# A change to a kernel

A Trainium2 kernel in raw Bass. Each change is traced through the code before it is run; then its result is given, and at the end why.

## The inputs

From the reference program:

~~~python
kernel_name = 'mk_adj_ffn_d1_adj_r2_10da6a'
_drawn_inputs = setup_inputs
def setup_inputs(seed: int=0):
    np.random.seed(seed)
    _w = jnp.asarray
    def _rec_inputs():
        import jax
        import jax.numpy as jnp
        _gk = jax.random.key(seed)
        x = -0.0002928 + 1 * jax.random.normal(jax.random.fold_in(_gk, 1), (128, 64, 128), jnp.float32)
        _a = jax.random.bernoulli(jax.random.fold_in(_gk, 2), 0.125, (64, 64))
        _a = jnp.logical_or(_a, jnp.swapaxes(_a, -1, -2))
        _a = jnp.logical_or(_a, jnp.eye(64, dtype=bool))
        adj = _a.astype(jnp.int32)
        return (x, adj)
    x, adj = _rec_inputs()
    def _L0_gnn_setup():
        import jax, jax.numpy as jnp
        import numpy as np
        ALPHA = 0.2
        key = jax.random.key(seed)
        k1, k2, k3, k4 = jax.random.split(key, 4)
        B, N, Din, Dout = (8, 1024, 128, 128)
        h = jax.random.normal(k1, (B, N, Din), dtype=jnp.float32)
        adj = jax.random.randint(k2, (N, N), 0, 2, dtype=jnp.int32)
        w_bound = float(np.sqrt(6.0 / (Din + Dout)))
        a_bound = float(np.sqrt(6.0 / (2 * Dout + 1)))
        W = jax.random.uniform(k3, (Din, Dout), dtype=jnp.float32, minval=-w_bound, maxval=w_bound)
        a = jax.random.uniform(k4, (2 * Dout, 1), dtype=jnp.float32, minval=-a_bound, maxval=a_bound)
        return {'h': h, 'adj': adj, 'W': W, 'a': a}
    _L0_gnn_all = _L0_gnn_setup()
    _L0_gnn_in = {k: v for k, v in _L0_gnn_all.items() if k in ('W', 'a')}
    del _L0_gnn_all
    def _L0_ffn_setup():
        import jax, jax.numpy as jnp
        import numpy as np
        B, S, D, H, E, K = (8, 4096, 128, 512, 8, 2)
        key = jax.random.key(seed)
        ks = jax.random.split(key, 7)
        s_in = 1.0 / np.sqrt(D)
        s_hid = 1.0 / np.sqrt(H)
        return {'x': jax.random.normal(ks[0], (B, S, D), dtype=jnp.float32), 'Wg': jax.random.uniform(ks[1], (E, D), jnp.float32, -s_in, s_in), 'bg': jax.random.uniform(ks[2], (E,), jnp.float32, -s_in, s_in), 'W1': jax.random.uniform(ks[3], (E, H, D), jnp.float32, -s_in, s_in), 'b1': jax.random.uniform(ks[4], (E, H), jnp.float32, -s_in, s_in), 'W2': jax.random.uniform(ks[5], (E, D, H), jnp.float32, -s_hid, s_hid), 'b2': jax.random.uniform(ks[6], (E, D), jnp.float32, -s_hid, s_hid)}
    _L0_ffn_all = _L0_ffn_setup()
    _L0_ffn_in = {k: v for k, v in _L0_ffn_all.items() if k in ('Wg', 'bg', 'W1', 'b1', 'W2', 'b2')}
    del _L0_ffn_all
    return {'x': x, 'adj': adj, 'L0_gnn_W': _L0_gnn_in['W'], 'L0_gnn_a': _L0_gnn_in['a'], 'L0_ffn_Wg': _L0_ffn_in['Wg'], 'L0_ffn_bg': _L0_ffn_in['bg'], 'L0_ffn_W1': _L0_ffn_in['W1'], 'L0_ffn_b1': _L0_ffn_in['b1'], 'L0_ffn_W2': _L0_ffn_in['W2'], 'L0_ffn_b2': _L0_ffn_in['b2']}
def setup_inputs(seed=0):
    import zlib
    import numpy as np
    out = dict(_drawn_inputs(seed))
    spreads = {}
    factors = {'L0_ffn_b1': 4.006, 'L0_ffn_b2': 3.186}
    for name, (base, spread) in spreads.items():
        noise = np.random.default_rng([zlib.crc32(name.encode()), seed]).standard_normal(out[name].shape)
        drawn = base * np.exp(spread * noise) if base else spread * noise
        out[name] = jnp.asarray(drawn.astype(out[name].dtype))
    for name, factor in factors.items():
        out[name] = (out[name] * factor).astype(out[name].dtype)
    return out
~~~

## The kernel

This version passes the check below. Parts that the changes do not touch are left out, as marked.

~~~python
import concourse.bass as bass
from concourse import mybir
from contextlib import ExitStack
F32 = mybir.dt.float32
F32R = mybir.dt.float32r
BF16 = mybir.dt.bfloat16
I32 = mybir.dt.int32
U32 = mybir.dt.uint32
ALU = mybir.AluOpType
ACT = mybir.ActivationFunctionType
AX = mybir.AxisListType.X
P = 128
NODES = 64
TOKENS = 128 * NODES
D = 128
H = 512
E = 8
SUB = 4
GROUP = SUB * P
GROUPS = TOKENS // GROUP
HC = H // P
WEIGHT, ID = D, D + 1
ROW = D + 2
CAP = TOKENS + GROUP
EPS = 1e-5
SLOPE = 0.2
BATCHES = [slice(0, 1), slice(1, 4), slice(4, 8), slice(8, 12), slice(12, GROUPS)]
BATCH = 4
FULL = TOKENS // GROUP
BUFS = 4
QUADS = 7
POOL_SUMS = 4
EARLY_SUMS = 6
STAGES = 5
MASKED = -1e30
META = 4
FIRST = 1
C_IDENT = 0
C_BEFORE = C_IDENT + P
C_EXPERT = C_BEFORE + P
C_BASE = C_EXPERT + 2 * SUB * E
C_TOKEN = C_BASE + SUB * E
C_PAD = C_TOKEN + 2 * SUB
C_FULL = C_PAD + SUB
C_END = C_FULL + FULL
def shape_constants(np):
    c = np.zeros((P, C_END), np.float32)
    c[:, C_IDENT:C_IDENT + P] = np.eye(P)
    c[:, C_BEFORE:C_BEFORE + P] = np.triu(np.ones((P, P)), 1)
    c[:, C_EXPERT:C_BASE] = np.tile(np.arange(E), 2 * SUB)
    c[:, C_BASE:C_TOKEN] = np.tile(np.arange(E) * CAP, SUB)
    for k in range(2):
        c[:, C_TOKEN + k * SUB:C_TOKEN + (k + 1) * SUB] = (np.arange(P)[:, None] * SUB + np.arange(SUB)[None, :]
                                                           + k * TOKENS - GROUP)
    c[:, C_PAD:C_FULL] = 2 * TOKENS + np.arange(P)[:, None] * SUB + np.arange(SUB)[None, :]
    c[:, C_FULL:C_END] = GROUP * (np.arange(FULL) + 1)
    return c
def gnn_moe_kernel(nc, x, adj, w, wt, a, wg_t, bg, w1_t, b1_t, w2_t, b2_t, consts, out):
    ctx = ExitStack()
    with ctx:
        def sb(name, shape, dt=F32):
            return ctx.enter_context(nc.sbuf_tensor(name, shape, dt))
        def sem(name):
            return ctx.enter_context(nc.semaphore(name))
        slots = nc.dram_tensor("expert_slots", [E * CAP, ROW], F32, kind="Internal").ap()
        moe_rows = nc.dram_tensor("moe_rows", [2 * TOKENS + GROUP, D], F32, kind="Internal").ap()
        moe_groups = moe_rows[0:2 * TOKENS, :].rearrange("(k g p s) d -> k g p (s d)", k=2, s=SUB, p=P)
        x_groups = x.rearrange("(g s p) d -> g p s d", s=SUB, p=P)
        out_groups = out.rearrange("(g s p) d -> g p s d", s=SUB, p=P)
        cst = sb("cst", [P, C_END])
        ident = cst[:, C_IDENT:C_IDENT + P]
        expert_no = cst[:, C_EXPERT:C_BASE].rearrange("p (k s e) -> p k s e", k=2, s=SUB)
        ident_b = sb("ident_b", [P, P], BF16)
        before_b = sb("before_b", [P, P], BF16)
        ones_b = sb("ones_b", [P, P], BF16)
        minus_half = sb("minus_half", [P, BATCH, SUB])
        act_scratch = sb("act_scratch", [P, 1])
        pool_scratch = sb("pool_scratch", [P, 1])
        w_sb = sb("w_sb", [P, D])
        wt_sb = sb("wt_sb", [P, D])
        a_sb = sb("a_sb", [P, 2])
        a_rep = sb("a_rep", [P, 2, P])
        w_a = sb("w_a", [P, 2, P])
        adj_i = sb("adj_i", [P, P], I32)
        mask_b = sb("mask_b", [P, SUB, P], BF16)
        wg_sb = sb("wg_sb", [P, E])
        bg_sb = sb("bg_sb", [P, E])
        b1_sb = sb("b1_sb", [P, E, HC])
        b2_sb = sb("b2_sb", [P, E])
        w1_raw = sb("w1_raw", [P, E, H])
        w2_raw = sb("w2_raw", [P, E, HC, D])
        w1_hi = sb("w1_hi", [P, E, H], F32R)
        w1_lo = sb("w1_lo", [P, E, H], F32R)
        w2_hi = sb("w2_hi", [P, E, HC, D], F32R)
        w2_lo = sb("w2_lo", [P, E, HC, D], F32R)
        pad_rows = sb("pad_rows", [P, SUB, ROW])
        x_all = sb("x_all", [P, GROUPS, SUB, D])
        bn1 = sb("bn1", [P, BATCH, SUB, 6])
        mv1 = sb("mv1", [P, GROUPS, SUB, 2])
        var1 = sb("var1", [P, GROUPS, SUB])
        rstd1 = sb("rstd1", [P, GROUPS, SUB])
        bn2 = sb("bn2", [P, SUB, 6])
        mv2 = sb("mv2", [P, SUB, 2])
        var2 = sb("var2", [P, SUB])
        rstd2 = sb("rstd2", [P, SUB])
        shift = sb("shift", [P, SUB])
        xn1 = sb("xn1", [P, SUB, D])
        xn1_t = sb("xn1_t", [P, GROUP])
        z = sb("z", [P, SUB, P])
        wh = sb("wh", [P, SUB, D])
        score = sb("score", [P, SUB, P])
        smax = sb("smax", [P, SUB])
        neg_max = sb("neg_max", [P, SUB])
        prob = sb("prob", [P, SUB, P])
        psum_row = sb("psum_row", [P, SUB])
        prob_t = sb("prob_t", [P, SUB, P])
        inv_sum = sb("inv_sum", [P, SUB])
        hrelu = sb("hrelu", [P, SUB, D])
        hexp = sb("hexp", [P, SUB, D])
        u = sb("u", [P, SUB, D])
        xr = sb("xr", [P, SUB, D])
        xn2 = [sb(f"xn2_{q}", [P, SUB, D]) for q in range(2)]
        rows = [sb(f"rows{q}", [P, 2, SUB, ROW]) for q in range(2)]
        xn2_t = sb("xn2_t", [P, GROUP])
        logit = sb("logit", [P, SUB, E])
        top = sb("top", [P, SUB, 8])
        top_i = sb("top_i", [P, SUB, 8], U32)
        gap = sb("gap", [P, SUB])
        gap_e = sb("gap_e", [P, SUB])
        gap_1 = sb("gap_1", [P, SUB])
        top_f = sb("top_f", [P, 2, SUB])
        above = sb("above", [P, SUB])
        chosen = sb("chosen", [P, 2, SUB, E])
        chosen_b = sb("chosen_b", [P, SUB, E], BF16)
        base = sb("base", [P, SUB, E])
        rank = sb("rank", [P, SUB, E])
        slot_p = sb("slot_p", [P, 2, SUB, E])
        slot_i = [sb(f"slot_i{q}", [P, 2 * SUB], I32) for q in range(2)]
        token_f = sb("token_f", [P, 2, SUB])
        count_f = sb("count_f", [P, GROUPS + 1, E])
        count_i = sb("count_i", [P, E], I32)
        blocks_f = sb("blocks_f", [P, E])
        blocks_i = sb("blocks_i", [P, E], I32)
        blocks_r = sb("blocks_r", [P, E])
        blocks_m = sb("blocks_m", [P, E])
        ones8 = sb("ones8", [P, E])
        until_f = sb("until_f", [P, E])
        until_i = sb("until_i", [P, E + 2], I32)
        late_f = sb("late_f", [P, GROUPS // 2 - 1])
        late_i = sb("late_i", [P, GROUPS // 2 - 1], I32)
        pairs_f = sb("pairs_f", [P, 1])
        short = sb("short", [P, FULL, 2, GROUPS // 2])
        due_f = sb("due_f", [P, FULL, 2])
        due_i = sb("due_i", [P, FULL, 2], I32)
        xs = sb("xs", [P, SUB, ROW])
        xh = sb("xh", [P, GROUP], F32R)
        xl = sb("xl", [P, GROUP], F32R)
        meta = sb("meta", [P, META, SUB, 2])
        hr = [v[:, :, :].rearrange("p s d -> p (s d)") for v in (z, score, prob, prob_t)]
        hh = sb("hh", [P, HC, GROUP], F32R)
        hl = sb("hl", [P, HC, GROUP], F32R)
        yb = sb("yb", [P, GROUP])
        ys = [hrelu, hexp, u, xr]
        ysi = [sb(f"ysi{b}", [P, SUB], I32) for b in range(BUFS)]
        def moe_in(k, g):
            free = E if k == 0 else E - 1
            home = ((w1_raw, w2_raw), (w1_hi, w1_lo, w2_hi))[k][g // free][:, g % free]
            return home.bitcast(F32) if len(home.shape) == 2 else home.bitcast(F32).rearrange("p c d -> p (c d)")
        bank = [ctx.enter_context(nc.psum_tensor(f"bank{n}", [P, 512], F32)) for n in range(8)]
        ps_t1, ps_z, ps_wh, ps_tp, ps_av, ps_t3, ps_route, ps_setup = bank
        ps_gate, ps_rank, ps_count = ps_route[:, 0:SUB * E], ps_setup[:, 0:SUB * E], ps_setup[:, 64:64 + E]
        ps_h = bank[0:4]
        ps_x, ps_y, ps_yt = bank[4:7]
        c_w = sem("c_w")
        c_wt = sem("c_wt")
        c_a = sem("c_a")
        c_adj0 = sem("c_adj0")
        c_adj1 = sem("c_adj1")
        c_cst = sem("c_cst")
        c_wg = sem("c_wg")
        c_bg = sem("c_bg")
        c_b1 = sem("c_b1")
        c_b2 = sem("c_b2")
        c_w1 = sem("c_w1")
        c_w2 = sem("c_w2")
        int_zeros = sem("int_zeros")
        row_zeros = sem("row_zeros")
        start_ok = sem("start_ok")
        a_rep_ok = sem("a_rep_ok")
        wa_ps = sem("wa_ps")
        wa_ok = sem("wa_ok")
        mask_ok = sem("mask_ok")
        pads_ok = sem("pads_ok")
        hi_ok = sem("hi_ok")
        lo_ok = sem("lo_ok")
        stats1_ok = sem("stats1_ok")
        stats2_ok = sem("stats2_ok")
        aggr1_ok = sem("aggr1_ok")
        aggr2_ok = sem("aggr2_ok")
        var1_ok = sem("var1_ok")
        var2_ok = sem("var2_ok")
        rstd1_ok = sem("rstd1_ok")
        rstd2_ok = sem("rstd2_ok")
        shift_ok = sem("shift_ok")
        xn1_ok = sem("xn1_ok")
        xn1_ps = sem("xn1_ps")
        xn1_t_ok = sem("xn1_t_ok")
        z_ps = sem("z_ps")
        wh_ps = sem("wh_ps")
        z_ok = sem("z_ok")
        wh_ok = sem("wh_ok")
        score_ok = sem("score_ok")
        max_ok = sem("max_ok")
        neg_ok = sem("neg_ok")
        exp_ok = sem("exp_ok")
        prob_ps = sem("prob_ps")
        prob_t_ok = sem("prob_t_ok")
        av_ps = sem("av_ps")
        inv_ok = sem("inv_ok")
        hrelu_ok = sem("hrelu_ok")
        hexp_ok = sem("hexp_ok")
        xr_ok = sem("xr_ok")
        u_ok = sem("u_ok")
        x2_ok = sem("x2_ok")
        xn2_ok = sem("xn2_ok")
        xn2_ps = sem("xn2_ps")
        xn2_t_ok = sem("xn2_t_ok")
        gate_ps = sem("gate_ps")
        logit_ok = sem("logit_ok")
        top_ok = sem("top_ok")
        topi_ok = sem("topi_ok")
        gap_ok = sem("gap_ok")
        gape_ok = sem("gape_ok")
        gap1_ok = sem("gap1_ok")
        topf_ok = sem("topf_ok")
        above_ok = sem("above_ok")
        p1_ok = sem("p1_ok")
        p2_ok = sem("p2_ok")
        chosen_ok = sem("chosen_ok")
        chosenb_ok = sem("chosenb_ok")
        rowid_ok = sem("rowid_ok")
        rowx_ok = sem("rowx_ok")
        rowp_ok = sem("rowp_ok")
        rank_ps = sem("rank_ps")
        rank_ok = sem("rank_ok")
        met = sem("met")
        slotp_ok = sem("slotp_ok")
        token_ok = sem("token_ok")
        slot_ok = sem("slot_ok")
        base_ok = sem("base_ok")
        count_ok = sem("count_ok")
        blocks_ok = sem("blocks_ok")
        late_ok = sem("late_ok")
        landed = sem("landed")
        pool_sum_ok = sem("pool_sum_ok")
        table_ok = sem("table_ok")
        pads_out = sem("pads_out")
        pad0_out = sem("pad0_out")
        xs_in = sem("xs_in")
        xs_ps = sem("xs_ps")
        xh_ok = sem("xh_ok")
        xl_ok = sem("xl_ok")
        meta_ok = sem("meta_ok")
        h_ps = sem("h_ps")
        r_ok = sem("r_ok")
        hh_even_ok = sem("hh_even_ok")
        hh_odd_ok = sem("hh_odd_ok")
        hl_ok = sem("hl_ok")
        y_ps = sem("y_ps")
        yb_ok = sem("yb_ok")
        yt_ps = sem("yt_ps")
        ys_ok = sem("ys_ok")
        stood = sem("stood")
        sum_ok = sem("sum_ok")
        final_ok = sem("final_ok")
        out_ok = sem("out_ok")
        due_met = sem("due_met")
        moe_got, moe_got1 = ([sem(f"{n}{g}") for g in range(GROUPS)] for n in ("moe_got", "moe_got1_"))
        x_in, rows_out = ([sem(f"{n}{q}") for q in range(2)] for n in ("x_in", "rows_out"))
        scattered = [sem(f"scattered{b}") for b in range(BUFS)]
        def tiles(ap):
            return ap[:, :].rearrange("p (t j) -> p t j", t=SUB)
        def later(n):
            return not isinstance(n, int) or n > 0
        def by_steps(eng, step):
            def at(t):
                step(t, [t - n if 0 <= t - n < GROUPS else None for n in range(STAGES)], t % 2, t // 2)
            for t in range(6):
                at(t)
            with eng.Fori(3, GROUPS // 2) as m:
                for q in range(2):
                    step(2 * m + q, [2 * m + (q - n) for n in range(STAGES)], q, m)
            for t in range(GROUPS, GROUPS + STAGES - 1):
                at(t)
        def block_bounds(eng):
            eng.wait_ge(table_ok, 1)
            return [0] + [eng.value_load(until_i[0:1, e:e + 1], min_val=1, max_val=TOKENS * 2 // GROUP + E)
                          for e in range(E)]
        def pairs_and_rest(eng):
            eng.wait_ge(table_ok, 1)
            return [eng.value_load(until_i[0:1, E + n:E + n + 1], min_val=1, max_val=most) for n, most in ((0, E), (1, 2))]
        def all_sent(eng, pairs, rest):
            for b in range(2):
                eng.wait_ge(scattered[b], pairs * (16 * SUB) + 16 * SUB * QUADS)
            eng.wait_ge(scattered[2], rest * (16 * SUB) + 16 * SUB * QUADS)
            eng.wait_ge(scattered[3], 16 * SUB * (QUADS + 1))
        block = ctx.enter_context(nc.Block())
        @block.sync
        def _(sp):
            sp.dma_start(a_sb[:, :], a).then_inc(c_a, 16)
            sp.dma_start(cst[:, :], consts).then_inc(c_cst, 16)
            sp.dma_start(x_all[:, 0, :, :], x_groups[0]).then_inc(x_in[0], 16)
            sp.dma_start(wt_sb[:, :], wt).then_inc(c_wt, 16)
            sp.wait_ge(int_zeros, 1)
            sp.dma_start(adj_i[0:NODES, 0:NODES], adj).then_inc(c_adj0, 16)
            sp.dma_start(adj_i[NODES:P, NODES:P], adj).then_inc(c_adj1, 16)
            sp.dma_start(w_sb[:, :], w).then_inc(c_w, 16)
            sp.dma_start(x_all[:, 1, :, :], x_groups[1]).then_inc(x_in[1], 16)
            sp.dma_start(wg_sb[:, :], wg_t).then_inc(c_wg, 16)
            sp.dma_start(bg_sb[:, :], bg.partition_broadcast(P)).then_inc(c_bg, 16)
            with sp.Fori(1, GROUPS // 2) as m:
                for q in range(2):
                    sp.wait_ge(x_in[q], 16 * m)
                    sp.dma_start(x_all[:, bass.ds(2 * m + q, 1), :, :],
                                 x_groups[bass.ds(2 * m + q, 1)].rearrange("g p s d -> p g s d")).then_inc(x_in[q], 16)
            sp.dma_start(w1_raw[:, :, :], w1_t).then_inc(c_w1, 16)
            sp.dma_start(w2_raw[:, :, :, :], w2_t).then_inc(c_w2, 16)
            sp.dma_start(b1_sb[:, :, :], b1_t).then_inc(c_b1, 16)
            sp.dma_start(b2_sb[:, :], b2_t).then_inc(c_b2, 16)
            def pass_on(m, q):
                g = 2 * m + q
                xn2_due, sent, passed = [v if isinstance(v, int) else nc.snap(v) for v in
                                         (SUB * g + SUB, 16 * 2 * SUB * m, 32 * g)]
                sp.wait_ge(xn2_ok, xn2_due)
                if later(m):
                    sp.wait_ge(rows_out[q], sent)
                if later(g):
                    sp.wait_ge(rowx_ok, passed)
                for k in range(2):
                    sp.dma_start(rows[q][:, k, :, 0:D], xn2[q][:, :, :]).then_inc(rowx_ok, 16)
# ... lines 341 to 345 left out
            sp.wait_ge(pads_ok, 1)
            sp.wait_ge(table_ok, 1)
            n = sp.value_load(count_i[0:1, 0:1], min_val=0, max_val=TOKENS)
            sp.dma_start(slots[bass.ds(n, GROUP), :].rearrange("(p s) r -> p s r", s=SUB), pad_rows[:, :, :]).then_inc(pad0_out, 16)
            bounds = block_bounds(sp)
            sp.wait_ge(pad0_out, 16)
            def load_block(first_row, i):
                sp.wait_ge(xs_ps, i + FIRST)
                sp.wait_ge(meta_ok, i + FIRST)
                sp.dma_start(xs[:, :, :], slots[bass.ds(first_row, GROUP), :].rearrange("(p s) r -> p s r", s=SUB)
                             ).then_inc(xs_in, 16)
# ... lines 357 to 373 left out
            def read_plane(k, g):
                sp.dma_start(moe_in(k, g), moe_groups[k, g]).then_inc((moe_got, moe_got1)[k][g], 16)
# ... lines 376 to 396 left out
            def first_rstd(b):
                n = BATCHES[b].stop - BATCHES[b].start
                pool.wait_ge(var1_ok, b + 1)
                nc.gpsimd.tensor_tensor(rstd1[:, BATCHES[b], :], var1[:, BATCHES[b], :], minus_half[:, 0:n, :], ALU.pow
                                        ).then_inc(rstd1_ok, 1)
            def step(t, groups, q, m):
                _, _, gx, _, gr = groups
                if isinstance(t, int) and t == 0:
                    first_rstd(0)
                if gx is not None:
                    pool.wait_ge(var2_ok, gx + 1)
                    if later(gx):
                        pool.wait_ge(xn2_ok, SUB * gx)
                    nc.gpsimd.tensor_tensor(rstd2[:, :], var2[:, :], minus_half[:, 0, :], ALU.pow).then_inc(rstd2_ok, 1)
                if isinstance(t, int) and t + 1 < len(BATCHES):
                    first_rstd(t + 1)
                if gr is not None:
                    pool.wait_ge(slot_ok, gr + 1)
                    pool.wait_ge(rowx_ok, 32 * (gr + 1))
                    pool.sem_inc(stood, 1)
                    for k in range(2):
                        for j in range(SUB):
                            nc.gpsimd.indirect_dma_start(
                                out=slots, out_offset=bass.IndirectOffsetOnAxis(
                                    ap=slot_i[q][:, k * SUB + j:k * SUB + j + 1], axis=0),
                                in_=rows[q][:, k, j, :], in_offset=None).then_inc(rows_out[q], 16)
            by_steps(pool, step)
            pairs, rest = pairs_and_rest(pool)
            def send_rows(i, b):
                pool.wait_ge(ys_ok, i + (FIRST + 2))
                pool.sem_inc(stood, 1)
                for t in range(SUB):
                    nc.gpsimd.indirect_dma_start(
                        out=moe_rows, out_offset=bass.IndirectOffsetOnAxis(ap=ysi[b][:, t:t + 1], axis=0),
                        in_=ys[b][:, t, :], in_offset=None).then_inc(scattered[b], 16)
            def land(b, sent):
                pool.wait_ge(scattered[b], sent * (16 * SUB))
                pool.sem_inc(landed, 1)
            def pool_sum(g):
                pool.wait_ge(moe_got[g], 16)
                x2 = x_all[:, g, :, :].rearrange("p s d -> p (s d)")
                nc.gpsimd.tensor_tensor(x2, x2, moe_in(0, g), ALU.add).then_inc(pool_sum_ok, 1)
# ... lines 439 to 458 left out
        def _(act):
            act.wait_ge(c_cst, 16)
            nc.scalar.copy(act_scratch[:, :], cst[:, 0:1]).then_inc(yb_ok, FIRST)
            def high_halves(e):
                act.wait_ge(c_w1, 16)
                act.wait_ge(c_w2, 16)
                nc.scalar.copy(w1_hi[:, bass.ds(e, 1), :].rearrange("p e h -> p (e h)"),
                               w1_raw[:, bass.ds(e, 1), :].rearrange("p e h -> p (e h)"))
                nc.scalar.copy(w2_hi[:, bass.ds(e, 1), :, :].rearrange("p e c d -> p (e c d)"),
                               w2_raw[:, bass.ds(e, 1), :, :].rearrange("p e c d -> p (e c d)")).then_inc(hi_ok, 1)
            act.wait_ge(wa_ps, 1)
            nc.scalar.copy(w_a[:, :, :], ps_setup[:, 0:2 * P].rearrange("p (k j) -> p k j", k=2)).then_inc(wa_ok, 1)
            def step(t, groups, q, m):
                g0, g1, gx, gl, _ = groups
                if g1 is not None:
                    act.wait_ge(neg_ok, g1 + 1)
                    if later(g1):
                        act.wait_ge(prob_ps, g1)
                    for j in range(SUB):
                        nc.scalar.activation(prob[:, j, :], score[:, j, :], ACT.Exp, bias=neg_max[:, j:j + 1],
                                             accum_out=psum_row[:, j:j + 1]).then_inc(exp_ok, 1)
                if g1 is not None:
                    act.wait_ge(prob_ps, g1 + 1)
                    if later(g1):
                        act.wait_ge(av_ps, g1)
                    nc.scalar.copy(prob_t[:, :, :], tiles(ps_tp)).then_inc(prob_t_ok, 1)
                if g0 is not None:
                    act.wait_ge(xn1_ps, g0 + 1)
                    if later(g0):
                        act.wait_ge(wh_ps, g0)
                    nc.scalar.copy(xn1_t[:, :], ps_t1[:, :]).then_inc(xn1_t_ok, 1)
                if gl is not None:
                    act.wait_ge(gap_ok, gl + 1)
                    nc.scalar.activation(gap_e[:, :], gap[:, :], ACT.Exp).then_inc(gape_ok, 1)
                if g1 is not None:
                    act.wait_ge(av_ps, g1 + 1)
                    act.wait_ge(inv_ok, g1 + 1)
                    if later(g1):
                        act.wait_ge(xr_ok, g1)
                        act.wait_ge(u_ok, g1)
                    for j in range(SUB):
                        last = nc.scalar.activation(hrelu[:, j, :], tiles(ps_av)[:, j, :], ACT.Relu, scale=inv_sum[:, j:j + 1])
                    last.then_inc(hrelu_ok, 1)
                    for j in range(SUB):
                        last = nc.scalar.activation(hexp[:, j, :], tiles(ps_av)[:, j, :], ACT.Exp, scale=inv_sum[:, j:j + 1])
                    last.then_inc(hexp_ok, 1)
                if g0 is not None:
                    act.wait_ge(z_ps, g0 + 1)
                    if later(g0):
                        act.wait_ge(score_ok, g0)
                    nc.scalar.copy(z[:, :, :], tiles(ps_z)).then_inc(z_ok, 1)
                if gx is not None:
                    act.wait_ge(shift_ok, gx + 1)
                    if later(gx - 1):
                        act.wait_ge(rowx_ok, 32 * (gx - 1))
                    for j in range(SUB):
                        nc.scalar.activation(xn2[q][:, j, :], x_all[:, bass.ds(gx, 1), j, :].rearrange("p g d -> p (g d)"), ACT.Identity, bias=shift[:, j:j + 1],
                                             scale=rstd2[:, j:j + 1]).then_inc(xn2_ok, 1)
                if gx is not None:
                    act.wait_ge(xn2_ps, gx + 1)
                    if later(gx):
                        act.wait_ge(gate_ps, gx)
                    nc.scalar.copy(xn2_t[:, :], ps_t3[:, :]).then_inc(xn2_t_ok, 1)
                if g0 is not None:
                    act.wait_ge(wh_ps, g0 + 1)
                    nc.scalar.copy(wh[:, :, :], tiles(ps_wh)).then_inc(wh_ok, 1)
                if not isinstance(t, int) and q == 0:
                    high_halves(m - 3)
                if isinstance(t, int) and GROUPS <= t < GROUPS + 3:
                    high_halves(t - GROUPS + 5)
# ... lines 529 to 532 left out
            def round_x(i):
                act.wait_ge(xs_ps, i + FIRST + 1)
                nc.scalar.copy(xh[:, :], ps_x[:, :]).then_inc(xh_ok, 1)
# ... lines 536 to 559 left out
        def _(dve):
# ... lines 561 to 565 left out
            dve.wait_ge(c_cst, 16)
            nc.vector.tensor_copy(ident_b[:, :], ident)
            nc.vector.tensor_copy(before_b[:, :], cst[:, C_BEFORE:C_BEFORE + P])
            nc.vector.tensor_copy(token_f[:, :, :], cst[:, C_TOKEN:C_PAD].rearrange("p (k s) -> p k s", k=2))
# ... lines 570 to 578 left out
            for t in range(SUB):
                last = nc.vector.tensor_scalar(mask_b[:, t, :], adj_i[:, :], 0, MASKED, ALU.is_le, ALU.mult)
            last.then_inc(mask_ok, 1)
            def first_stats(b):
# ... lines 583 to 594 left out
            def step(t, groups, q, m):
# ... lines 596 to 636 left out
                if g1 is not None:
                    dve.wait_ge(z_ok, g1 + 1)
                    nc.vector.scalar_tensor_tensor(score[:, :, :], z[:, :, :], SLOPE, z[:, :, :], ALU.mult, ALU.max
                                                   ).then_inc(score_ok, 1)
# ... lines 641 to 708 left out
                        dve.wait_ge(rank_ps, gl)
                    nc.vector.tensor_tensor(chosen_b[:, :, :], chosen[:, 0, :, :], chosen[:, 1, :, :], ALU.add
                                            ).then_inc(chosenb_ok, 1)
                if gx is not None:
                    dve.wait_ge(rstd2_ok, gx + 1)
                    if later(gx):
                        dve.wait_ge(xn2_ok, SUB * gx)
                    nc.vector.scalar_tensor_tensor(shift[:, :], mv2[:, :, 0], -1.0, rstd2[:, :], ALU.mult, ALU.mult
                                                   ).then_inc(shift_ok, 1)
                if gl is not None:
                    dve.wait_ge(gape_ok, gl + 1)
                    nc.vector.tensor_scalar(gap_1[:, :], gap_e[:, :], 1.0, None, ALU.add).then_inc(gap1_ok, 1)
                if gl is not None:
                    if later(m + (q - 2)):
                        dve.wait_ge(rows_out[1 - q], 16 * 2 * SUB * (m + (q - 2)))
                    dve.wait_ge(gap1_ok, gl + 1)
                    nc.vector.reciprocal(rows[1 - q][:, 0, :, WEIGHT], gap_1[:, :]).then_inc(p1_ok, 1)
                    dve.wait_ge(p1_ok, gl + 1)
                    nc.vector.tensor_tensor(rows[1 - q][:, 1, :, WEIGHT], gap_e[:, :], rows[1 - q][:, 0, :, WEIGHT], ALU.mult
                                            ).then_inc(p2_ok, 1)
                    dve.wait_ge(token_ok, gl + 1)
                    dve.wait_ge(above_ok, gl + 1)
                    nc.vector.scalar_tensor_tensor(rows[1 - q][:, 0, :, ID].bitcast(I32), above[:, :], float(TOKENS), token_f[:, 0, :],
                                                   ALU.mult, ALU.add)
                    nc.vector.scalar_tensor_tensor(rows[1 - q][:, 1, :, ID].bitcast(I32), above[:, :], -float(TOKENS), token_f[:, 1, :],
                                                   ALU.mult, ALU.add).then_inc(rowid_ok, 1)
                if isinstance(t, int) and t + 1 < len(BATCHES):
                    first_stats(t + 1)
                if not isinstance(t, int) and q == 1:
                    low_halves(m - 3)
                if isinstance(t, int) and GROUPS < t < GROUPS + 4:
                    low_halves(t - GROUPS + 4)
            def low_halves(e):
                dve.wait_ge(hi_ok, e + 1)
                for lo, raw, hi in ((w1_lo[:, bass.ds(e, 1), :], w1_raw[:, bass.ds(e, 1), :], w1_hi[:, bass.ds(e, 1), :]),
                                    (w2_lo[:, bass.ds(e, 1), :, :], w2_raw[:, bass.ds(e, 1), :, :],
                                     w2_hi[:, bass.ds(e, 1), :, :])):
                    flat = "p e h -> p (e h)" if raw is not None and len(raw.shape) == 3 else "p e c d -> p (e c d)"
                    last = nc.vector.tensor_tensor(lo.rearrange(flat), raw.rearrange(flat), hi.rearrange(flat).bitcast(F32),
                                                   ALU.subtract)
                last.then_inc(lo_ok, 1)
            by_steps(dve, step)
            dve.wait_ge(count_ok, GROUPS)
            nc.vector.tensor_copy(count_i[:, :], count_f[:, GROUPS, :])
            nc.vector.tensor_scalar(blocks_f[:, :], count_f[:, GROUPS, :], float(GROUP - 1), 1.0 / GROUP, ALU.add, ALU.mult
                                    ).then_inc(blocks_ok, 1)
            dve.wait_ge(blocks_ok, 1)
            nc.vector.tensor_scalar(blocks_i[:, :], blocks_f[:, :], 0.5 - 0.5 / GROUP, None, ALU.subtract).then_inc(blocks_ok, 1)
            dve.wait_ge(blocks_ok, 2)
            nc.vector.tensor_copy(blocks_r[:, :], blocks_i[:, :]).then_inc(blocks_ok, 1)
            dve.wait_ge(blocks_ok, 3)
            nc.vector.tensor_scalar(blocks_m[:, :], blocks_r[:, :], 1.0, None, ALU.max).then_inc(blocks_ok, 1)
            dve.wait_ge(blocks_ok, 4)
            nc.vector.tensor_tensor_scan(until_f[:, :], ones8[:, :], blocks_m[:, :], 0.0, ALU.mult, ALU.add).then_inc(blocks_ok, 1)
            dve.wait_ge(blocks_ok, 5)
            nc.vector.tensor_copy(until_i[:, 0:E], until_f[:, :])
            nc.vector.tensor_scalar(until_i[:, E:E + 1], until_f[:, E - 1:E], 0.5, 0.75 - FULL, ALU.mult, ALU.add
                                    ).then_inc(blocks_ok, 1)
            dve.wait_ge(blocks_ok, 6)
            nc.vector.tensor_copy(pairs_f[:, :], until_i[:, E:E + 1]).then_inc(blocks_ok, 1)
            nc.vector.tensor_tensor(short[:, :, :, :], cst[:, C_FULL:C_END][:, :, None, None].to_broadcast([P, FULL, 2, GROUPS // 2]),
                                    count_f[:, 0:GROUPS, 0].rearrange("p (m q) -> p q m", q=2)[:, None, :, :]
                                    .to_broadcast([P, FULL, 2, GROUPS // 2]), ALU.is_gt).then_inc(blocks_ok, 1)
            dve.wait_ge(blocks_ok, 7)
            nc.vector.scalar_tensor_tensor(blocks_f[:, 0:1], pairs_f[:, :], -2.0, until_f[:, E - 1:E], ALU.mult, ALU.add
                                           ).then_inc(blocks_ok, 1)
            dve.wait_ge(blocks_ok, 8)
            nc.vector.tensor_reduce(due_f[:, :, :], short[:, :, :, :], AX, ALU.add).then_inc(blocks_ok, 1)
            dve.wait_ge(blocks_ok, 9)
            nc.vector.tensor_scalar(until_i[:, E + 1:E + 2], blocks_f[:, 0:1], float(BUFS * QUADS + 1), None, ALU.subtract)
            dve.wait_ge(blocks_ok, 10)
            nc.vector.tensor_scalar(due_i[:, :, :], due_f[:, :, :], 16.0 * 2 * SUB, 16.0 * 2 * SUB, ALU.mult, ALU.max
                                    ).then_inc(table_ok, 1)
            pairs, rest = pairs_and_rest(dve)
            def low_x(i):
                dve.wait_ge(xh_ok, i + 1)
                nc.vector.tensor_tensor(xl[:, :], ps_x[:, :], xh[:, :].bitcast(F32), ALU.subtract).then_inc(xl_ok, 1)
            def keep_meta(i):
                dve.wait_ge(xs_in, 16 * (i + 1))
                nc.vector.tensor_copy(meta[:, bass.ds(i & (META - 1), 1), :, :].rearrange("p n t k -> p (n t) k"),
                                      xs[:, :, WEIGHT:ROW]).then_inc(meta_ok, 1)
            def weigh(i, b, sent):
                kept = (i + META) & (META - 1)
                dve.wait_ge(meta_ok, i + FIRST + 1)
                dve.wait_ge(yt_ps, i + 2)
                if later(sent):
                    dve.wait_ge(scattered[b], sent * (16 * SUB))
                nc.vector.tensor_tensor(ys[b][:, :, :], tiles(ps_yt), meta[:, bass.ds(kept, 1), :, 0].rearrange("p n t -> p (n t)")
                                        [:, :, None].to_broadcast([P, SUB, D]), ALU.mult)
                nc.vector.tensor_copy(ysi[b][:, :], meta[:, bass.ds(kept, 1), :, 1].rearrange("p n t -> p (n t)").bitcast(I32)
                                      ).then_inc(ys_ok, 1)
            def halve_hidden(i):
                dve.wait_ge(ys_ok, i + FIRST)
                for c in range(HC):
                    if c % 2 == 0:
                        dve.wait_ge(r_ok, HC * i + (c + 1))
                        nc.vector.tensor_copy(hh[:, c, :], hr[c]).then_inc(hh_even_ok, 1)
                    if c == 0:
                        keep_meta(i + 1)
                    if c % 2 == 0:
                        dve.wait_ge(hh_even_ok, HC // 2 * i + (c // 2 + 1))
                    else:
                        dve.wait_ge(hh_odd_ok, HC // 2 * i + (c // 2 + 1))
                    nc.vector.tensor_tensor(hl[:, c, :], hr[c], hh[:, c, :].bitcast(F32), ALU.subtract
                                            ).then_inc(hl_ok, 1)
                low_x(i + 1)
            def turn(i, b, sent):
                halve_hidden(i + 1)
                weigh(i, b, sent)
            nc.vector.tensor_scalar(late_f[:, :], count_f[:, 2:GROUPS:2, E - 1], float(GROUP - 1), 1.0 / GROUP, ALU.add, ALU.mult
                                    ).then_inc(late_ok, 1)
            dve.wait_ge(late_ok, 1)
            nc.vector.tensor_scalar(late_i[:, :], late_f[:, :], 0.5 - 0.5 / GROUP, None, ALU.subtract).then_inc(late_ok, 1)
            dve.wait_ge(late_ok, 2)
            nc.vector.tensor_copy(late_f[:, :], late_i[:, :]).then_inc(late_ok, 1)
            dve.wait_ge(late_ok, 3)
            nc.vector.tensor_tensor(late_i[:, :], late_f[:, :], until_f[:, E - 2:E - 1].to_broadcast([P, GROUPS // 2 - 1]), ALU.add
                                    ).then_inc(late_ok, 1)
            keep_meta(0)
            low_x(0)
            halve_hidden(0)
            for b in range(BUFS):
                turn(b, b, 0)
            with dve.Fori(1, QUADS) as m:
                for b in range(BUFS):
                    turn(BUFS * m + b, b, m)
            with dve.Fori(0, pairs) as n:
                for b in range(2):
                    turn(2 * n + (BUFS * QUADS + b), b, n + QUADS)
            with dve.Fori(0, rest) as r:
                turn(2 * pairs + r + BUFS * QUADS, 2, r + QUADS)
            def low_sum(g):
                dve.wait_ge(moe_got[g], 16)
                x2 = x_all[:, g, :, :].rearrange("p s d -> p (s d)")
                nc.vector.tensor_tensor(x2, x2, moe_in(0, g), ALU.add).then_inc(sum_ok, 1)
            for g in range(EARLY_SUMS):
                low_sum(g)
            weigh(2 * pairs + rest + BUFS * QUADS, 3, QUADS)
            for g in range(EARLY_SUMS, GROUPS - POOL_SUMS):
                low_sum(g)
            for g in range(GROUPS):
                dve.wait_ge(moe_got1[g], 16)
                if g < GROUPS - POOL_SUMS:
                    dve.wait_ge(sum_ok, g + 1)
                else:
                    dve.wait_ge(pool_sum_ok, g - (GROUPS - POOL_SUMS) + 1)
                x2 = x_all[:, g, :, :].rearrange("p s d -> p (s d)")
                nc.vector.tensor_tensor(x2, x2, moe_in(1, g), ALU.add).then_inc(final_ok, 1)
        @block.tensor
        def _(pe):
            pe.wait_ge(c_cst, 16)
            pe.wait_ge(c_wt, 16)
            pe.wait_ge(a_rep_ok, 1)
            nc.tensor.matmul(ps_setup[:, 0:P], wt_sb[:, :], a_rep[:, 0, :], start=True, stop=True).then_inc(xs_ps, FIRST)
            nc.tensor.matmul(ps_setup[:, P:2 * P], wt_sb[:, :], a_rep[:, 1, :], start=True, stop=True).then_inc(wa_ps, 1)
            def step(t, groups, q, m):
                g0, g1, gx, gl, _ = groups
                if g1 is not None:
                    if later(g1):
                        pe.wait_ge(prob_t_ok, g1)
                    for j in range(SUB):
                        pe.wait_ge(exp_ok, SUB * g1 + (j + 1))
                        last = nc.tensor.transpose(tiles(ps_tp)[:, j, :], prob[:, j, :], ident)
                    last.then_inc(prob_ps, 1)
                if g0 is not None:
                    if later(g0):
                        pe.wait_ge(xn1_t_ok, g0)
                    for j in range(SUB):
                        pe.wait_ge(xn1_ok, SUB * g0 + (j + 1))
                        last = nc.tensor.transpose(tiles(ps_t1)[:, j, :], xn1[:, j, :], ident)
                    last.then_inc(xn1_ps, 1)
                if g1 is not None:
                    pe.wait_ge(prob_t_ok, g1 + 1)
                    pe.wait_ge(wh_ok, g1 + 1)
                    if later(g1):
                        pe.wait_ge(hexp_ok, g1)
                    for j in range(SUB):
                        last = nc.tensor.matmul(tiles(ps_av)[:, j, :], prob_t[:, j, :], wh[:, j, :], start=True, stop=True)
                    last.then_inc(av_ps, 1)
                if gl is not None:
                    pe.wait_ge(chosenb_ok, gl + 1)
                    if later(gl):
                        pe.wait_ge(count_ok, gl)
                    nc.tensor.matmul(ps_rank, before_b[:, :], chosen_b[:, :, :], start=True, stop=False)
                    for j in range(SUB - 1):
                        nc.tensor.matmul(ps_rank[:, (j + 1) * E:SUB * E].rearrange("p (t e) -> p t e", e=E), ones_b[:, :],
                                         chosen_b[:, j:j + 1, :].to_broadcast([P, SUB - 1 - j, E]), start=False, stop=False)
                    for j in range(SUB):
                        last = nc.tensor.matmul(ps_count, ones_b[:, :], chosen_b[:, j, :], start=False, stop=j == SUB - 1)
                    last.then_inc(rank_ps, 1)
                if g0 is not None:
                    pe.wait_ge(xn1_t_ok, g0 + 1)
                    if later(g0):
                        pe.wait_ge(z_ok, g0)
                    else:
                        pe.wait_ge(wa_ok, 1)
                        pe.wait_ge(mask_ok, 1)
                    nc.tensor.matmul(ps_z[:, :], ident_b[:, :], mask_b[:, :, :], start=True, stop=False)
                    nc.tensor.matmul(ps_z[:, :], w_a[:, 1, :], xn1_t[:, :], start=False, stop=False)
                    for j in range(SUB):
                        last = nc.tensor.matmul(tiles(ps_z)[:, j, :], xn1_t[:, j * P:(j + 1) * P], w_a[:, 0, :],
                                                start=False, stop=j == SUB - 1)
                    last.then_inc(z_ps, 1)
                if gx is not None:
                    if later(gx):
                        pe.wait_ge(xn2_t_ok, gx)
                    for j in range(SUB):
                        pe.wait_ge(xn2_ok, SUB * gx + (j + 1))
                        last = nc.tensor.transpose(tiles(ps_t3)[:, j, :], xn2[q][:, j, :], ident)
                    last.then_inc(xn2_ps, 1)
                if g0 is not None:
                    if later(g0):
                        pe.wait_ge(wh_ok, g0)
                    else:
                        pe.wait_ge(c_w, 16)
                    for j in range(SUB):
                        last = nc.tensor.matmul(tiles(ps_wh)[:, j, :], xn1_t[:, j * P:(j + 1) * P], w_sb[:, :],
                                                start=True, stop=True)
                    last.then_inc(wh_ps, 1)
                if gx is not None:
                    pe.wait_ge(xn2_t_ok, gx + 1)
                    if later(gx):
                        pe.wait_ge(logit_ok, gx)
                    else:
                        pe.wait_ge(c_wg, 16)
                    for j in range(SUB):
                        last = nc.tensor.matmul(ps_gate[:, j * E:(j + 1) * E], xn2_t[:, j * P:(j + 1) * P], wg_sb[:, :],
                                                start=True, stop=True)
                    last.then_inc(gate_ps, 1)
            by_steps(pe, step)
            bounds = block_bounds(pe)
            def transpose_x(i):
                pe.wait_ge(xs_in, 16 * (i + 1))
                for t in range(SUB):
                    last = nc.tensor.transpose(ps_x[:, t * P:(t + 1) * P], xs[:, t, 0:D], ident)
                last.then_inc(xs_ps, 1)
            def transpose_y(i):
                pe.wait_ge(yb_ok, i + (FIRST + 1))
                pe.wait_ge(ys_ok, i + (1 + FIRST))
                for t in range(SUB):
                    last = nc.tensor.transpose(ps_yt[:, t * D:(t + 1) * D], yb[:, t * P:(t + 1) * P], ident)
                last.then_inc(yt_ps, 1)
            transpose_x(0)
            for e in range(E):
                pe.wait_ge(lo_ok, e + 1)
                with pe.Fori(bounds[e], bounds[e + 1]) as i:
                    pe.wait_ge(xh_ok, i + 1)
                    for c in range(HC):
                        chunk = slice(c * P, (c + 1) * P)
                        nc.tensor.matmul(ps_h[c][:, :], w1_hi[:, e, chunk], xh[:, :], start=True, stop=False)
                        nc.tensor.matmul(ps_h[c][:, :], w1_lo[:, e, chunk], xh[:, :], start=False, stop=False)
                        if c == 0:
                            pe.wait_ge(xl_ok, i + 1)
                        nc.tensor.matmul(ps_h[c][:, :], w1_hi[:, e, chunk], xl[:, :], start=False, stop=True
                                         ).then_inc(h_ps, 1)
                    transpose_x(i + 1)
                    transpose_y(i - 1)
                    for c in range(HC):
                        if c % 2 == 0:
                            pe.wait_ge(hh_even_ok, HC // 2 * i + (c // 2 + 1))
                        else:
                            pe.wait_ge(hh_odd_ok, HC // 2 * i + (c // 2 + 1))
                        nc.tensor.matmul(ps_y[:, :], w2_hi[:, e, c, :], hh[:, c, :], start=c == 0, stop=False)
                        nc.tensor.matmul(ps_y[:, :], w2_lo[:, e, c, :], hh[:, c, :], start=False, stop=False)
                        pe.wait_ge(hl_ok, HC * i + (c + 1))
                        last = nc.tensor.matmul(ps_y[:, :], w2_hi[:, e, c, :], hl[:, c, :], start=False, stop=c == HC - 1)
                    last.then_inc(y_ps, 1)
            transpose_y(bounds[E] - 1)
def kernel(x, adj, L0_gnn_W, L0_gnn_a, L0_ffn_Wg, L0_ffn_bg, L0_ffn_W1, L0_ffn_b1, L0_ffn_W2, L0_ffn_b2):
    import numpy as np
    import concourse.bacc as bacc
    from concourse.bass_utils import run_bass_kernel_spmd
    def laid(v):
        return np.ascontiguousarray(v)
    w1, w2 = np.asarray(L0_ffn_W1), np.asarray(L0_ffn_W2)
    arrays = {
        "x": laid(np.asarray(x).reshape(TOKENS, D)),
        "adj": laid(np.asarray(adj)),
        "w": laid(np.asarray(L0_gnn_W)),
        "wt": laid(np.asarray(L0_gnn_W).T),
        "a": laid(np.asarray(L0_gnn_a).reshape(2, D).T),
        "wg_t": laid(np.asarray(L0_ffn_Wg).T),
        "bg": laid(np.asarray(L0_ffn_bg)),
        "w1_t": laid(w1.transpose(2, 0, 1)),
        "b1_t": laid(np.asarray(L0_ffn_b1).reshape(E, HC, P).transpose(2, 0, 1)),
        "w2_t": laid(w2.reshape(E, D, HC, P).transpose(3, 0, 2, 1)),
        "b2_t": laid(np.asarray(L0_ffn_b2).T),
        "consts": shape_constants(np),
    }
    nc = bacc.Bacc("TRN2", target_bir_lowering=False, num_devices=1)
    aps = {n: nc.dram_tensor(n, v.shape, mybir.dt.from_np(v.dtype), kind="ExternalInput").ap() for n, v in arrays.items()}
    out = nc.dram_tensor("out", (TOKENS, D), F32, kind="ExternalOutput").ap()
    gnn_moe_kernel(nc, **aps, out=out)
    r = run_bass_kernel_spmd(nc, [arrays], core_ids=[0])
    return r.results[0]["out"].reshape(128, NODES, D)
~~~

## The check

Each version is built for the chip and then run in the instruction-level simulator with its race detector on. The run must end, and the outputs must be finite and agree with the reference within bounds. A version can fail by a data race, a semaphore race, a deadlock, NaN or inf, wrong values, a read of memory that it has not written, or a refusal by the build. The simulator fills memory that was never written with NaN and refuses most reads of bytes that still belong to an earlier tile. The race detector takes semaphore waits and drains, with what follows from them, as order. Queue order serves between TensorE's matmuls and transposes, except in the row-tile case below; on another engine it does not order a compute instruction's write after an earlier compute instruction's read, whatever the distance. It also counts as data races, when nothing orders them, two engines on one PSUM bank and 32-partition quadrant, reads included; two matmuls from different row tiles of one tiling mode into one bank and quadrant; and two Pool instructions in which different Q7 cores both read or both write the same 16 partitions, the cores being counted from each operand's start partition. A wait on an engine's compute instruction covers its earlier compute instructions. Most reads of SBUF or PSUM bytes last written under another tensor's name are refused, padding included.

## Change 1, to the kernel above

~~~diff
--- before.py
+++ after.py
@@ -30,6 +30,7 @@
 BUFS = 4
 QUADS = 7
 POOL_SUMS = 4
+FILL_STEP, FILL_NORM, FILL_TABLE = 3, 8, 45
 EARLY_SUMS = 6
 STAGES = 5
 MASKED = -1e30
@@ -861,11 +862,15 @@
             pe.wait_ge(a_rep_ok, 1)
             nc.tensor.matmul(ps_setup[:, 0:P], wt_sb[:, :], a_rep[:, 0, :], start=True, stop=True).then_inc(xs_ps, FIRST)
             nc.tensor.matmul(ps_setup[:, P:2 * P], wt_sb[:, :], a_rep[:, 1, :], start=True, stop=True).then_inc(wa_ps, 1)
+            def fill(tile, n):
+                for _ in range(n):
+                    nc.tensor.matmul(tiles(tile), ident_b[:, :], mask_b[:, :, :], start=True, stop=True)
             def step(t, groups, q, m):
                 g0, g1, gx, gl, _ = groups
                 if g1 is not None:
                     if later(g1):
                         pe.wait_ge(prob_t_ok, g1)
+                    fill(ps_tp, FILL_STEP)
                     for j in range(SUB):
                         pe.wait_ge(exp_ok, SUB * g1 + (j + 1))
                         last = nc.tensor.transpose(tiles(ps_tp)[:, j, :], prob[:, j, :], ident)
@@ -912,6 +917,7 @@
                 if gx is not None:
                     if later(gx):
                         pe.wait_ge(xn2_t_ok, gx)
+                    fill(ps_t3, FILL_NORM)
                     for j in range(SUB):
                         pe.wait_ge(xn2_ok, SUB * gx + (j + 1))
                         last = nc.tensor.transpose(tiles(ps_t3)[:, j, :], xn2[q][:, j, :], ident)
@@ -936,6 +942,9 @@
                                                 start=True, stop=True)
                     last.then_inc(gate_ps, 1)
             by_steps(pe, step)
+            pe.wait_ge(table_ok, 1)
+            pe.wait_ge(z_ok, GROUPS)
+            fill(ps_z, FILL_TABLE)
             bounds = block_bounds(pe)
             def transpose_x(i):
                 pe.wait_ge(xs_in, 16 * (i + 1))
~~~

### Trace

1. The hunks, in order.
 - Constants `FILL_STEP, FILL_NORM, FILL_TABLE = 3, 8, 45`.
 - A helper `fill(tile, n)`: n matmuls of `ident_b` (stationary, bf16 [128,128]) by `mask_b` (moving, bf16 [128,4,128]) into `tiles(tile)`, with start and stop both True.
 - In the g1 part: 3 fills into `ps_tp` (bank 3) after `prob_t_ok >= g1`, before the prob transposes.
 - In the gx part: 8 fills into `ps_t3` (bank 5) after `xn2_t_ok >= gx`, before the xn2 transposes.
 - After `by_steps`: waits `table_ok >= 1` and `z_ok >= GROUPS`, then 45 fills into `ps_z` (bank 1), before `block_bounds`.

2. Operand legality. `tiles(ap)` is `ap[:, :].rearrange("p (t j) -> p t j", t=SUB)`, so [128,4,128] fp32: 512 columns, 2 KiB, one bank. Moving is 512 columns of bf16, stationary 128 columns of bf16, both in SBUF. The kernel already issues `matmul(ps_z[:, :], ident_b[:, :], mask_b[:, :, :], ...)` with a 2-D output of the same count; here output and moving have the same 3-D shape. `FILL_*` are module-level ints, and `fill` is defined before `step` runs. Legal.

3. Who writes `ident_b` and `mask_b` before the first fill? `ident_b` is written by `tensor_copy(ident_b, ident)` on VectorE, earlier than the mask writes, whose last carries `mask_ok`. The tensor engine waits `mask_ok >= 1` in the g0 part at g0 = 0, i.e. step t=0. The first g1 fill is at t=1 (g1 = t-1 = 0), after it on the same queue; the first gx fill is at t=2. A wait on VectorE's `mask_ok` covers earlier VectorE instructions, `ident_b` included. Neither buffer is printed as written again. Closed.

4. Bank 3 at g1. Who else touches `ps_tp` in the loop? ScalarE reads it by `nc.scalar.copy(prob_t, tiles(ps_tp)).then_inc(prob_t_ok, 1)`. At g1=0 there has been no reader. At g1=1 the wait is `prob_t_ok >= 1`, the copy for group 0; at g1=15, `prob_t_ok >= 15`. The fills follow that wait, so the copy is complete. The next copy waits `prob_ps >= g1+1`, incremented by the last transpose, which follows the fills in TensorE order; MATMULs complete in program order by the Trainium skill's TensorE page. Does finite mask data remain? Each transpose covers 128 columns and four cover all 512, so every fill value (0 or -1e30) is overwritten; transposes do not accumulate onto it, being whole groups that write with start as in the existing code, where the bank already held the previous group's values.

5. Bank 5 at gx. Its reader is `nc.scalar.copy(xn2_t, ps_t3).then_inc(xn2_t_ok, 1)`. At gx=0 nothing has read; at gx=1 the wait is 1, at gx=15 it is 15. The fills follow, then `xn2_ps` is raised by the last transpose. Other names on bank 5 (`ps_y`) belong to the second phase. Could the fills and the ScalarE read for the same gx overlap? That copy needs `xn2_ps >= gx+1`, after them. Ordered, and all columns are rewritten.

6. Do the fills create a cycle? They wait on nothing of their own and sit after existing waits, so only time is added.

7. Bank 1 after the loop. GROUPS = 8192/512 = 16. Last use of `ps_z` by TensorE is g0=15 at t=15; its reader `nc.scalar.copy(z, tiles(ps_z)).then_inc(z_ok, 1)` reaches 16 at group 15. `z_ok >= 16` is met and covers the read. `table_ok` is raised by VectorE after `count_ok >= GROUPS`, which depends on `rank_ps` of the last group, issued in step t=18, before this point; VectorE does not wait for fill work. Its `low_halves` waits on `hi_ok`, from ScalarE's in-step code. No cycle. `block_bounds` waits on the same `table_ok` again, which passes.

8. Bank 1 afterwards: `ps_h[1]` is bank[1]. The first chunk's matmul with start=True rewrites 512 columns after the 45 fills, on the same queue. Could a phase-two reader of bank 1 already run? Readers wait on `h_ps`, raised by later matmuls. Different data types in row tiles do not arise: K is 128 and M 128 throughout.

9. Does delaying `transpose_x(0)` harm a neighbour? `load_block` waits `xs_ps` (FIRST raised at setup), and later ones wait on the increment after the transpose. Delay only. The left-out VectorE and ScalarE lines might read banks 3 or 5, but names tie those to `ps_tp` and `ps_t3`, whose printed readers are the ScalarE copies.

10. Weighing: no fault was found. Fill results are never consumed. The riskiest new access is the 45 writes to bank 1 beside ScalarE's last `z` copy, closed by `pe.wait_ge(z_ok, GROUPS)`. The forecast is a pass.

Verdict before the run: it passes the check (chance of passing: 95 in 100).

### Result

The version passed the check. It also gave the right result on a Trainium2 chip.

## Why change 1 passed

A near version failed with a data race:

~~~text
PsumBankConflict: PSUM bank conflict (core 0): DVE READ(bank6) and the earlier PE WRITE(bank6) both use PSUM bank 6, partitions 0-31, and nothing orders them: the earlier instruction is PE instruction #90 and engine DVE is only synchronized with PE instructions through #86.
Prior Instruction I-3882 :  PE Matmult out=[dt.float32@bank6_set+128:[[512, 128], [1, 384]]] in=[dt.bfloat16@mask_b_set:[[512, 128], [1, 384]], dt.bfloat16@ident_b_set:[[128, 128], [1, 128]]] start_tensor_calc=True stop_tensor_calc=True tile_size=(128, 128) tile_position=(0, 0) 
[cut]
~~~

From that version to this one:

~~~diff
--- before.py
+++ after.py
@@ -31,5 +31,5 @@
 QUADS = 7
 POOL_SUMS = 4
-FILL_STEP, FILL_NORM, FILL_TABLE = 4, 10, 60
+FILL_STEP, FILL_NORM, FILL_TABLE = 3, 8, 45
 EARLY_SUMS = 6
 STAGES = 5
@@ -171,5 +171,4 @@
         ps_t1, ps_z, ps_wh, ps_tp, ps_av, ps_t3, ps_route, ps_setup = bank
         ps_gate, ps_rank, ps_count = ps_route[:, 0:SUB * E], ps_setup[:, 0:SUB * E], ps_setup[:, 64:64 + E]
-        ps_fill = ps_route[:, P:SUB * P]
         ps_h = bank[0:4]
         ps_x, ps_y, ps_yt = bank[4:7]
@@ -864,14 +863,13 @@
             nc.tensor.matmul(ps_setup[:, 0:P], wt_sb[:, :], a_rep[:, 0, :], start=True, stop=True).then_inc(xs_ps, FIRST)
             nc.tensor.matmul(ps_setup[:, P:2 * P], wt_sb[:, :], a_rep[:, 1, :], start=True, stop=True).then_inc(wa_ps, 1)
-            def fill(n):
+            def fill(tile, n):
                 for _ in range(n):
-                    nc.tensor.matmul(ps_fill.rearrange("p (t j) -> p t j", j=P), ident_b[:, :], mask_b[:, 0:SUB - 1, :],
-                                     start=True, stop=True)
+                    nc.tensor.matmul(tiles(tile), ident_b[:, :], mask_b[:, :, :], start=True, stop=True)
             def step(t, groups, q, m):
                 g0, g1, gx, gl, _ = groups
                 if g1 is not None:
-                    fill(FILL_STEP)
                     if later(g1):
                         pe.wait_ge(prob_t_ok, g1)
+                    fill(ps_tp, FILL_STEP)
                     for j in range(SUB):
                         pe.wait_ge(exp_ok, SUB * g1 + (j + 1))
@@ -918,7 +916,7 @@
                     last.then_inc(z_ps, 1)
                 if gx is not None:
-                    fill(FILL_NORM)
                     if later(gx):
                         pe.wait_ge(xn2_t_ok, gx)
+                    fill(ps_t3, FILL_NORM)
                     for j in range(SUB):
                         pe.wait_ge(xn2_ok, SUB * gx + (j + 1))
@@ -946,5 +944,6 @@
             by_steps(pe, step)
             pe.wait_ge(table_ok, 1)
-            fill(FILL_TABLE)
+            pe.wait_ge(z_ok, GROUPS)
+            fill(ps_z, FILL_TABLE)
             bounds = block_bounds(pe)
             def transpose_x(i):
~~~

The easiest break is a filler matmul landing in a PSUM bank that another engine is still reading. The checker's rule is one bank and 32-partition quadrant, reads included; the Trainium skill's PSUM page says the same of the chip, even for disjoint columns.

Each fill now writes a bank whose earlier reader has just been waited for: `pe.wait_ge(prob_t_ok, g1)` before `fill(ps_tp, FILL_STEP)` (bank 3), `pe.wait_ge(xn2_t_ok, gx)` before `fill(ps_t3, FILL_NORM)` (bank 5), and `pe.wait_ge(z_ok, GROUPS)` before `fill(ps_z, FILL_TABLE)` (bank 1). At group 0 the loop banks have no earlier copy. The next ScalarE copy waits for `prob_ps` or `xn2_ps`, raised by transposes behind the fills. No accumulation group is open in these banks, so `start=True` clears no needed bit, and the fill data is overwritten before any read.

The near version wrote `ps_route[:, P:SUB * P]`, the bank of `ps_gate`, with fills placed before the waits. Its message shows the 384-column write at bank 6, offset 128, against a VectorE read of bank 6, synchronized only through PE instruction #86 while the fill is #90. The read is likely that of `ps_gate`, whose line is left out. Separate columns gave no protection.

The trace in hindsight. The forecast was right. Steps 4, 5 and 7 decided it, pairing each filled bank with its reader and wait. Step 6 is false in "wait on nothing of their own and sit after existing waits": the last hunk adds `pe.wait_ge(table_ok, 1)` and `pe.wait_ge(z_ok, GROUPS)`. Step 7 treats both and finds no cycle, rightly, but its "VectorE does not wait for fill work" holds only for the 45 table fills before `table_ok`: the loop fills stand ahead of the `rank_ps` matmuls on the TensorE queue. Step 4's "write with start as in the existing code" is a guess, since the transpose calls print no flag; the pass settles that the values come out right. Step 8 names the wrong chunk: bank 1 is `ps_h[1]`, so the matmul with `start=True` of chunk c = 1, the second, rewrites it, still after the 45 fills; its readers' wait on `h_ps` is in left-out lines. Step 9 rested on left-out lines for other readers of banks 3 and 5, and its names are incomplete, since bank 3 is also `ps_h[3]` and bank 5 also `ps_y` in the second phase; the pass leaves no conflict there under the checker. The chip run also gave the right result.

To carry over. When adding filler matmuls whose result is discarded, choose their PSUM bank by its readers on other engines: every earlier read of that bank and quadrant must be waited for first, because unused columns of a shared bank are no protection.
